# A change to a kernel

A Trainium2 kernel in raw Bass. Each change is traced through the code before it is run; then its result is given, and at the end why.

## The inputs

From the reference program:

~~~python
kernel_name = 'mk_gps_d2_gnn_r8_f0ffe3'
~~~

The reference program's inputs, by name, type and shape:

~~~text
x: float32 [3125, 512]
src: int32 [53125]
dst: int32 [53125]
edge_attr_32: float32 [53125, 32]
edge_attr_4: float32 [53125, 4]
L0_gnn_Wk: float32 [512, 512]
L0_gnn_bk: float32 [512]
L0_gnn_Wq: float32 [512, 512]
L0_gnn_bq: float32 [512]
L0_gnn_Wv: float32 [512, 512]
L0_gnn_bv: float32 [512]
L0_gnn_Wff: float32 [512, 512]
L0_gnn_bff: float32 [512]
L0_mix_qkv_w: float32 [1536, 512]
L0_mix_qkv_b: float32 [1536]
L0_mix_out_w: float32 [512, 512]
L0_mix_out_b: float32 [512]
L0_mix_ln_gamma: float32 [512]
L0_mix_ln_beta: float32 [512]
L0_ffn_Wg: float32 [512, 8]
L0_ffn_bg: float32 [8]
L0_ffn_W1: float32 [8, 512, 256]
L0_ffn_b1: float32 [8, 256]
L0_ffn_W2: float32 [8, 256, 512]
L0_ffn_b2: float32 [8, 512]
L1_gnn_W_pre0: float32 [128, 128]
L1_gnn_b_pre0: float32 [128]
L1_gnn_W_pre1: float32 [128, 128]
L1_gnn_W_nd0: float32 [128, 128]
L1_gnn_b_nd0: float32 [128]
L1_gnn_W_nd1: float32 [128, 128]
L1_gnn_W_g1: float32 [256, 256]
L1_gnn_b_g1: float32 [256]
L1_gnn_W_g2: float32 [256, 256]
L1_gnn_b_g2: float32 [256]
L1_gnn_W_f1: float32 [32, 32]
L1_gnn_W_f2: float32 [32, 512]
L1_gnn_W_s1: float32 [384, 32]
L1_gnn_W_s2: float32 [32, 512]
L1_gnn_W_o0: float32 [128, 128]
L1_gnn_b_o0: float32 [128]
L1_gnn_W_o1: float32 [128, 128]
L1_mix_W_qkv: float32 [1536, 512]
L1_mix_W_proj: float32 [512, 512]
L1_mix_b_proj: float32 [512]
L1_ffn_Wg: float32 [512, 16]
L1_ffn_bg: float32 [16]
L1_ffn_We: float32 [16, 512, 512]
L1_ffn_be: float32 [16, 512]
~~~

## The kernel

This version passes the check below. Parts that the changes do not touch are left out, as marked.

~~~python
from contextlib import ExitStack
import concourse.bass as bass
from concourse import mybir
F32 = mybir.dt.float32
I32 = mybir.dt.int32
I16 = mybir.dt.int16
BF16 = mybir.dt.bfloat16
F16 = mybir.dt.float16
ALU = mybir.AluOpType
ACT = mybir.ActivationFunctionType
AX = mybir.AxisListType.X
RMAX = bass.bass_isa.ReduceOp.max
P = 128
N = 3125
D = 512
NT = -(-N // P)
NP = NT * P
E = 53125
EU = 16
ET = -(-E // (P * EU)) * EU
EB = ET // EU
EH = EU // 2
# ... lines 23 to 31 left out
QF = 256
# ... lines 33 to 36 left out
HID = 32
STATS = 7
ST = (ET * P + NT * (P - 1)) // P
SB = 20
SN = ST // SB
SQ = SB // 4
SS = SB // 2
# ... lines 44 to 54 left out
DW = 3 * P + HID
SW = 3 * P + D
def need(eng, sem, value):
    if isinstance(value, int) and value <= 0:
        return
    eng.wait_ge(sem, value)
# ... lines 61 to 73 left out
class Stage:
# ... lines 75 to 84 left out
    def sb(self, name, shape, dt=F32):
        return self.ctx.enter_context(self.nc.sbuf_tensor(f"{self.name}_{name}", shape, dt))
    def ps(self, name, shape, dt=F32):
        return self.ctx.enter_context(self.nc.psum_tensor(f"{self.name}_{name}", shape, dt))
    def sem(self, name):
        self.sems.append(self.nc.alloc_semaphore(name=f"{self.name}_{name}"))
        return self.sems[-1]
class Steps:
    def __init__(self, eng, sem, per_pass):
        self.eng, self.sem, self.per_pass, self.base, self.k = eng, sem, per_pass, 0, 0
# ... lines 95 to 103 left out
def norm_factors(vec, s_step, at, keep, tmp, eps=1e-5):
# ... lines 105 to 124 left out
def clear_sums(act, s_z, zero, acc, width):
    rows = acc[1].rearrange("(p r) w -> p (r w)", p=P)
# ... lines 127 to 174 left out
def sort_keys(vec, s_k, s_key, s_cnt, sort, keep):
# ... lines 176 to 212 left out
        cols = slice(SORT_W * c, SORT_W * (c + 1))
# ... lines 214 to 219 left out
    def rows(c):
        cols = slice(SORT_W * c, SORT_W * (c + 1))
# ... lines 222 to 243 left out
def front0(nc, io, keep):
    with Stage(nc, "f0") as s:
        sort = keep.sort
        W = s.sb("w", [P, KC, 3 * D])
        bias, bq, bkv = s.sb("bias", [P, 3, D]), s.sb("bq", [P, KC]), s.sb("bkv", [P, 2, D])
# ... lines 249 to 252 left out
        rows, xin = s.sb("rows", [P, 3, D]), s.sb("xin", [P, 2, D])
# ... lines 254 to 263 left out
        s_w, s_wm = [s.sem(f"weights{k}") for k in range(3)], [s.sem(f"mixer_weights{k}") for k in range(3)]
# ... lines 265 to 282 left out
        with nc.Block() as block:
            @block.sync
            def _(sp):
# ... lines 286 to 321 left out
                def queries(i):
                    rows = io["att_rows"][0].rearrange("(t p) f -> p t f", p=P)[:, U * i:U * (i + 1), :]
# ... lines 324 to 352 left out
            def _(vec):
# ... lines 354 to 391 left out
                def tables(i):
                    for j in range(U):
# ... lines 394 to 396 left out
                        for w in range(3):
# ... lines 398 to 400 left out
                            vec.tensor_tensor(rows[:, w, :], acc[w][:], bias[:, w, :], ALU.add).then_inc(s_rows, 1)
# ... lines 402 to 444 left out
            def _(act):
                act.wait_ge(s_gb, 32)
                def tables(i):
                    for j in range(U):
# ... lines 449 to 451 left out
                        act.activation(xnT[:, (0, 1, 0, 1, 2)[j], :], tpn[:], ACT.Copy).then_inc(s_xT, 1)
# ... lines 453 to 457 left out
                        for c in range(KC):
                            cols = slice(P * c, P * (c + 1))
                            ins = act.activation(xhT[:, (0, 1, 0, 1, 1)[j], cols], tph[:, cols], ACT.Identity,
                                                 bias=beta[:, c:c + 1], scale=gamma[:, c:c + 1])
                        ins.then_inc(s_xhT, 1)
                passes(act, NB, tables)
                def mix(b):
                    for k in range(2):
                        act.wait_ge(s_y, 2 * b + k + 1)
                        need(act, s_el, 2 * (b - 1) + k + 1)
                        act.activation(e[:, k, :], y[:, k, :], ACT.Relu, scale=-1.0).then_inc(s_e, 1)
                        act.wait_ge(s_e, 4 * b + 2 * k + 1)
                        act.activation(e[:, k, :], e[:, k, :], ACT.Exp, scale=-1.0).then_inc(s_e, 1)
# ... lines 471 to 476 left out
                act.activation(loc_l[:], tph[0:ST // 4, :].rearrange("c (k p) -> c k p", k=4), ACT.Copy).then_inc(s_loc_l, 1)
# ... lines 478 to 480 left out
            def _(pe):
# ... lines 482 to 526 left out
                def queries(b, k, i):
                    pe.wait_ge(s_x[k], 16 * (i + 1))
                    if isinstance(b, int) and b == 0:
                        pe.wait_ge(s_wm[0], 16)
# ... lines 531 to 539 left out
                def row_product(b, k, w, s_read, count):
                    need(pe, s_read, count)
                    if isinstance(b, int) and b == 0:
                        pe.wait_ge(s_wm[w], 16)
# ... lines 544 to 550 left out
                def sums(b, last):
                    pe.wait_ge(s_v, b + 1)
                    pe.wait_ge(s_el, 2 * b + 2)
                    for c in range(KC):
                        cols = slice(P * c, P * (c + 1))
                        ins = pe.matmul(pkv[:, c, 0:P + 1], y[:, 1, cols], v[:, c, :], start=False, stop=last and c % 2 == 1,
                                        skip_group_check=True)
# ... lines 558 to 575 left out
                for k in range(4):
                    ins = pe.transpose(tph[0:ST // 4, P * k:P * (k + 1)], keep.loc[:, ST // 4 * k:ST // 4 * (k + 1)], keep.ident[:])
# ... lines 578 to 585 left out
def scores0(nc, io, keep):
    with Stage(nc, "s0") as s:
        ix = s.sb("ix", [P, SB], I32)
        krow = s.sb("krow", [P, SS, D])
# ... lines 590 to 595 stand in the diff
        s_ix = [s.sem(f"indices{h}") for h in range(2)]
        s_line = [s.sem(f"line{j}") for j in range(SQ)]
# ... lines 598 to 613 stand in the diff
                    for k in range(SB):
                        t = SB * b + k
                        if k % SS == 0:
                            pool.wait_ge(s_ix[k // SS], b + 1)
                        need(pool, s_att, t - SS + 1)
                        pool.indirect_dma_start(
                            krow[:, k % SS, :], None, io["att_rows"][1],
                            bass.IndirectOffsetOnAxis(ap=ix[:, k:k + 1], axis=0),
# ... lines 622 to 624 left out
            def _(vec):
# ... lines 626 to 634 left out
                                      krow[:, k % SS, :].rearrange("p (h d) -> p h d", h=H), AX, ALU.add).then_inc(s_att, 1)
                def body(b):
                    for k in range(SB):
                        t = SB * b + k
# ... lines 639 to 649 stand in the diff
                def equals(b, j):
                    q = SQ * b + j
                    act.wait_ge(s_bc, q + 1)
                    need(act, s_same, q if j == 0 else q - 1)
                    act.activation(away[:, j % 2, :], pd[j % 2][:], ACT.Abs, bias=neg[:]).then_inc(s_away, 1)
                    act.wait_ge(s_away, q + 1)
                    need(act, s_mm, SB * (b - 1) + 4 * (j + 1))
                    act.activation(same[:, j, :], away[:, j % 2, :], ACT.Relu, scale=-1.0, bias=1.0).then_inc(s_same, 1)
                indices(0, 0)
                def body(b):
                    for j in range(SQ):
                        equals(b, j)
                        if j == 1:
# ... lines 663 to 672 stand in the diff
                    need(pe, s_away, q if j == 0 else q - 1)
                    pe.matmul(pd[j % 2][:], ones1[:], line[:, j, :], start=True, stop=True).then_inc(s_bc, 1)
                def expand(b, j, node):
                    later = None
                    pe.wait_ge(s_same, SQ * b + j + 1)
                    for a in range(4):
# ... lines 679 to 683 left out
                        if a == 1 and t + 4 < ST:
                            later = owned(nc, mybir.EngineType.PE, keep, SQ * b + j + 1)
                    return later
                node = owned(nc, mybir.EngineType.PE, keep, 0)
                spread(0, 0)
                for q in range(ST // 4):
# ... lines 690 to 695 stand in the diff
        empty = s.sb("empty", [P, ST])
        s_m, s_all, s_b, s_exp, s_t = (s.sem(n) for n in ("max", "max_all", "shift", "exps", "steps"))
        flat = keep.att[:].rearrange("p t h -> p (t h)")
        with nc.Block() as block:
# ... lines 700 to 704 left out
            def _(act):
                act.wait_ge(s_b, 1)
                act.activation(flat, flat, ACT.Exp, bias=m[:, 2:3], scale=DH ** -0.5).then_inc(s_exp, 1)
# ... lines 708 to 717 left out
def messages0(nc, io, keep):
    with Stage(nc, "m0") as s:
# ... lines 720 to 723 left out
        pm = [s.ps(f"pm{k}", [P, 2 * D]) for k in range(4)]
# ... lines 725 to 728 left out
        with nc.Block() as block:
# ... lines 730 to 746 left out
            def _(vec):
                vec.memset(keep.acc[:], 0.0).then_inc(s_clear, 1)
                vec.wait_ge(s_clear, 1)
                def message(b, k):
                    t = SB * b + k
                    vec.wait_ge(s_g[k % SS], 16 * (2 * b + k // SS + 1))
                    rows = by_head(vrow[:, k % SS, :])
                    weights = keep.att[:, bass.ds(t, 1), :].rearrange("p t h -> p (t h)")
                    vec.tensor_tensor(rows, rows, over_head(weights), ALU.mult).then_inc(s_msg, 1)
                def add(t, k, node):
                    vec.wait_ge(s_mm, t + 1)
                    need(vec, s_add, t)
                    vec.tensor_tensor(keep.acc[:, node, :], keep.acc[:, node, :], pm[k % 4][:, 0:ACCW], ALU.add).then_inc(s_add, 1)
# ... lines 760 to 771 left out
            def _(act):
                act.wait_ge(s_num, 16)
                def indices(b, h):
                    need(act, s_mm, SB * (b - 1) + SS * (h + 1))
                    act.activation(ix[:, SS * h:SS * (h + 1)], keep.slot[:, bass.ds(SB * b + SS * h, SS), 0], ACT.Copy).then_inc(s_ix[h], 1)
                def equals(b, j):
# ... lines 778 to 784 left out
                    act.activation(same[:, j], away[:, j % 2], ACT.Relu, scale=-1.0, bias=1.0).then_inc(s_same, 1)
# ... lines 786 to 795 left out
            def _(pe):
                def body(b):
                    for k in range(SB):
                        t = SB * b + k
                        if k % 4 == 0:
                            pe.wait_ge(s_same, SQ * b + k // 4 + 1)
# ... lines 802 to 816 left out
        ins = pe.transpose(bank[:, P * c:P * (c + 1)], kv[:, c, 0:P], ident[:])
# ... lines 818 to 820 left out
        cols = slice(P * c, P * (c + 1))
        ins = pe.matmul(bank[:, cols], ksum[:, c, :], q[:, cols], start=True, stop=True)
# ... lines 823 to 827 left out
def merge0(nc, io, keep):
    with Stage(nc, "g0") as s:
# ... lines 830 to 835 left out
        s_w, s_extra, s_bias, s_res = s.sem("weights"), s.sem("output_biases"), s.sem("bias_sum"), s.sem("with_biases")
# ... lines 837 to 840 left out
        with nc.Block() as block:
# ... lines 842 to 898 left out
            def _(act):
                act.dma_start(w_out[:], io["w_out0"].rearrange("(c p) n -> p c n", p=P)).then_inc(s_w, 16)
                act.dma_start(W[:], io["w_ff"].rearrange("(c p) n -> p c n", p=P)).then_inc(s_w, 16)
                def normalizers(i, j):
# ... lines 903 to 905 left out
                    act.activation(zq[:, n % 2, :], pn[n % 2][:], ACT.Copy, bias=1e-8).then_inc(s_zq, 1)
                def turned(i, j):
# ... lines 908 to 910 left out
                    act.activation(aT[:, j, :], tpa[n % 2][:], ACT.Copy).then_inc(s_aT, 1)
                act.wait_ge(s_kv, 1)
                act.activation(kvT[:], pk[1][:], ACT.Copy).then_inc(s_kvT, 1)
                normalizers(0, 0)
                turned(0, 0)
                for c in range(KC):
                    act.wait_ge(s_kw, c + 1)
                    act.activation(kvw[:, c, :], pk[c % 2][:], ACT.Copy).then_inc(s_kvw, 1)
# ... lines 919 to 926 left out
            def _(pe):
# ... lines 928 to 940 left out
                turn_kv(pe, keep.kv, keep.ident, pk[1]).then_inc(s_kv, 1)
# ... lines 942 to 981 left out
def gates0(nc, io, keep):
    with Stage(nc, "r0") as s:
# ... lines 984 to 996 left out
        padded, rows = s.sb("padded", [P, NX0], I32), s.sb("rows", [P, 2, NT], I32)
# ... lines 998 to 1007 left out
        s_w, s_up, s_xn, s_tp, s_xT, s_l, s_lT, s_g, s_e, s_v = (s.sem(n) for n in (
            "weights", "constants", "normed", "transposed", "xT", "logits", "logitsT", "turned", "exps", "steps"))
# ... lines 1010 to 1193 left out
def experts0(nc, io, keep):
    with Stage(nc, "e0") as s:
        FC = QF // P
        RX, RY = 6, 4
        xrow, xT = s.sb("xrow", [P, RX, D]), s.sb("xT", [P, 2, D])
        pre, hid, hT = (s.sb(n, [P, 2, QF]) for n in ("pre", "hid", "hT"))
        y = s.sb("y", [P, RY, D])
        tp, py = ([s.ps(f"{n}{k}", [P, D]) for k in range(2)] for n in ("tp", "py"))
        ph, tg = ([s.ps(f"{n}{k}", [P, D]) for k in range(2)] for n in ("ph", "tg"))
        zero = s.sb("zero", [P, 2 * D])
        count, lower, spare = s.sb("count", [P, ET]), s.sb("lower", [P, P]), s.sb("spare", [P, 1])
        line, junk = s.sb("line", [P, 2, EH, P], I16), s.sb("junk", [P, 2, P])
        go, leads = s.sb("go", [P, 2, ET]), s.sb("leads", [P, ET], I32)
        s_low, s_cnt, s_lead, s_lead_out = (s.sem(n) for n in ("lower", "counts", "lead_steps", "leads_out"))
        s_line = [s.sem(f"line{k}") for k in range(2)]
        s_zero, s_z = s.sem("zero"), s.sem("sums_cleared")
        s_x, s_out = ([s.sem(f"{n}{k}") for k in range(r)] for n, r in (("gathered", RX), ("row_out", RY)))
        s_tp, s_xT, s_h, s_pre, s_hid, s_tg, s_hT, s_mm, s_y = (s.sem(n) for n in (
            "transposed", "xT", "hidden", "biased", "gelus", "gelusT", "hT", "products", "rows"))
        with nc.Block() as block:
# ... lines 1214 to 1278 left out
            def _(act):
                def turned(n):
# ... lines 1281 to 1303 left out
            def _(pe):
# ... lines 1305 to 1312 left out
                def hidden(n):
# ... lines 1314 to 1345 left out
def tables1(nc, io, keep):
    with Stage(nc, "t1") as s:
# ... lines 1348 to 1357 left out
        srow, drow = s.sb("srow", [P, U, D]), s.sb("drow", [P, U, DW])
# ... lines 1359 to 1361 left out
        s_w, s_wab = s.sem("weights"), s.sem("folded")
# ... lines 1363 to 1376 left out
        with nc.Block() as block:
            @block.sync
            def _(sp):
# ... lines 1380 to 1387 left out
                def body(i):
# ... lines 1389 to 1392 left out
                    sp.dma_start(by_d[:, U * i:U * (i + 1), :], drow[:]).then_inc(s_rout, 16)
                    sp.dma_start(by_s[:, U * i:U * (i + 1), 0:3 * P], drow[:, :, 0:3 * P]).then_inc(s_rout, 16)
# ... lines 1395 to 1491 left out
            def _(act):
# ... lines 1493 to 1499 left out
                def turned(i):
                    need(act, s_xout, 16 * U * (i - 1))
                    need(act, s_x1, i - 1)
                    for j in range(U):
                        act.wait_ge(s_tp, U * i + j + 1)
                        act.activation(xT[:, i % 2, :, P * j:P * (j + 1)], tp[j % 2][:].rearrange("p (c n) -> p c n", c=KC),
                                       ACT.Copy).then_inc(s_xT, 1)
# ... lines 1507 to 1509 left out
                def norms(i):
                    act.wait_ge(s_sum, 2 * (i + 1))
                    need(act, s_g1, 4 * i)
                    act.activation(n1[:], sq[:, 0, :], ACT.Sqrt, scale=1.0 / 3.0).then_inc(s_n1, 1)
                def residuals(i):
                    act.wait_ge(s_v, NORM * (i + 1))
                    for j in range(U):
                        n = U * i + j
                        act.wait_ge(s_xn, n + 1)
                        act.activation(keep.X[:, n, :], keep.X[:, n, :], ACT.Identity, bias=resid[:, 1, n:n + 1],
                                       scale=resid[:, 0, n:n + 1]).then_inc(s_res, 1)
# ... lines 1521 to 1526 left out
                def body(i):
                    need(act, s_pr, U * i)
                    for h in range(2):
                        act.wait_ge(s_p0, 2 * i + h + 1)
                        act.activation(p0[:, HW * h:HW * (h + 1)], pr[h][:, 0:HW], ACT.Identity, bias=b_pre0[:]).then_inc(s_p0T, 1)
                    need(act, s_g2, 4 * i)
                    for k in range(4):
                        f, h = k // 2, k % 2
                        act.wait_ge(s_g1, 4 * i + k + 1)
                        act.activation(g1[:, f, HW * h:HW * (h + 1)], pg[k][:, 0:HW], ACT.Silu,
                                       bias=b_g[:, 0, f:f + 1]).then_inc(s_g1T, 1)
                    need(act, s_rout, ROUT * i)
                    for j in range(U):
                        act.wait_ge(s_pr, U * i + j + 1)
                        act.activation(drow[:, j, :], pr[j % 2][:, 0:DW], ACT.Copy).then_inc(s_drow, 1)
                    need(act, s_nd, U * i)
                    for k in range(4):
                        f, h = k // 2, k % 2
                        act.wait_ge(s_g2, 4 * i + k + 1)
                        act.activation(g2[:, f, HW * h:HW * (h + 1)], pg[k][:, 0:HW], ACT.Identity,
                                       bias=b_g[:, 1, f:f + 1]).then_inc(s_g2T, 1)
# ... lines 1548 to 1556 left out
            def _(pe):
# ... lines 1558 to 1571 left out
                def hidden(i):
# ... lines 1573 to 1580 left out
                def destinations(i):
                    pe.wait_ge(s_p0T, 2 * (i + 1))
                    for j in range(U):
# ... lines 1584 to 1589 left out
                        pe.matmul(pr[j % 2][:, 3 * P:DW], p0[:, cols], w_s[:, 0, :], start=True, stop=True).then_inc(s_pr, 1)
# ... lines 1591 to 1612 left out
                for i in range(NB):
                    scalars(i)
                    hidden(i)
# ... lines 1616 to 1620 left out
def edges1(nc, io, keep):
    with Stage(nc, "m1") as s:
        S, R, B = 12, 4, 4
# ... lines 1624 to 1633 stand in the diff
        ksum, z = s.sb("ksum", [P, KC, H]), key[0:H, 0:P]
        two, extra = s.sb("two", [2, P]), s.sb("extra", [2, D])
# ... lines 1636 to 1655 stand in the diff
        s_prod, s_ip, s_ipT, s_h, s_soft, s_hid, s_wm, s_wf, s_w2, s_xs, s_st, s_same, s_msg, s_seg, s_row = (s.sem(n) for n in (
            "pair_products", "inner", "innerT", "hidden_sums", "soft_steps", "hidden", "weight_products", "factors", "edge_weights", "scaled",
            "steps", "same", "messages", "sums", "rows"))
# ... lines 1659 to 1664 stand in the diff
            "mixer_products", "queries", "keys", "values", "kv_sums", "kv"))
        DV = 6
        PX = 4
# ... lines 1668 to 1671 left out
        def slot(b, k):
            return (EU * b + k) // SLOTS, k % SLOTS
        def at(b, k):
            if isinstance(b, int) and not 0 <= EU * b + k < ET:
                return None
            return b + k // EU, k % EU
        with nc.Block() as block:
            @block.sync
            def _(sp):
                def line_in(g):
# ... lines 1682 to 1690 stand in the diff
                    else:
                        sp.wait_ge(s_px, PX * (min(m - 2, NT - 1)) + 2)
                        need(sp, s_pq, m - 2 - NT + 1)
                    n, cols = m % NT, slice(DH2 * h, DH2 * (h + 1))
                    sp.dma_start(xT[:, m % 2, cols], io["xhT"][n][:, cols]).then_inc(s_x[m % 2], 16)
                sp.dma_start(ig[:].rearrange("p k t -> p (k t)"), io["gather_ix"][:, :]).then_inc(s_ig, 16)
                sp.dma_start(il[:], io["lead_ix1"][:, :]).then_inc(s_il, 16)
                groups, ahead = ET // B, SLOTS // B
# ... lines 1699 to 1710 stand in the diff
                    if g == ahead * (NT + 3) + 1:
                        sp.wait_ge(s_px, PX * NT)
                        sp.dma_start(heads, io["heads"][:, :]).then_inc(s_heads, 16)
            @block.gpsimd
            def _(pool):
                def gather(b, k):
                    t = EU * b + k
                    need(pool, s_msg, t - S + 1)
                    need(pool, s_h, 4 * b + k // 4 - 1)
                    for n, row, table in ((0, drow[:, k % SD, :], io["drow"]), (1, srow[:, (EU * b + k) % S, :], io["srow"])):
                        pool.indirect_dma_start(
                            row, None, table,
                            bass.IndirectOffsetOnAxis(ap=ig[:, n, t:t + 1], axis=0),
# ... lines 1724 to 1743 left out
                for b in range(EB):
                    body(b)
                scatter(EB - 1, EU - 3)
                scatter(EB - 1, EU - 2)
                scatter(EB - 1, EU - 1)
                for r in range(R):
                    pool.wait_ge(s_add[r], 16 * (ET // R))
            @block.vector
            def _(vec):
                vec.memset(val[:, :, P:P + 1], 1.0).then_inc(s_val, 1)
# ... lines 1754 to 1762 stand in the diff
                def pair(b, k):
                    vec.wait_ge(s_g[(EU * b + k) % S], 32 * ((EU * b + k) // S + 1))
                    vectors = drow[:, k % SD, 0:3 * P]
                    vec.tensor_tensor(vectors, vectors, srow[:, (EU * b + k) % S, 0:3 * P], ALU.mult).then_inc(s_prod, 1)
                def hidden(b, k):
                    q = 4 * b + k // B
                    vec.wait_ge(s_soft, 3 * (q + 1))
                    need(vec, s_wm, B * (q - 1))
                    vec.scalar_tensor_tensor(hid[:, k // B % 2, :], ph[:], 0.0, soft[:], ALU.max, ALU.add).then_inc(s_hid, 1)
                def equals(b, k):
                    q = 4 * b + k // B
                    vec.wait_ge(s_line[q % G], 16 * (q // G + 1))
                    need(vec, s_seg, B * (q - 1))
# ... lines 1776 to 1778 left out
                def message(b, k):
                    t, par = EU * b + k, k % 2
# ... lines 1781 to 1788 left out
                    vec.tensor_tensor(ws, pws[par][:], ws, ALU.mult).then_inc(s_w2, 1)
# ... lines 1790 to 1804 left out
                    vec.tensor_tensor(msgs[:, 0:P], msgs[:, 0:P], dot[:, par, :], ALU.add).then_inc(s_msg, 1)
                    st.end()
                def mixer(b, k):
# ... lines 1808 to 1825 left out
                    if n is not None and j == 2:
                        vec.wait_ge(s_pq, n + 1)
                        vec.tensor_scalar(q[:], px[:], 0.0, DH ** -0.5, ALU.max, ALU.add).then_inc(s_q, 1)
# ... lines 1829 to 1831 left out
                    if n is not None and j == 5:
                        vec.wait_ge(s_ps, n + 1)
                        vec.tensor_tensor(q[:], q[:], px[:], ALU.mult).then_inc(s_qd, 1)
# ... lines 1835 to 1846 left out
                def residual(n):
# ... lines 1848 to 1851 left out
                    vec.tensor_tensor(vectors, vectors, px[:, P:D].rearrange("p (c u) -> p c u", c=3), ALU.add).then_inc(s_x1, 1)
                def kv_sums(n, part):
# ... lines 1854 to 1856 left out
                    vec.tensor_tensor(kvs[:, chunks, :], kvs[:, chunks, :],
                                      px[:, 0:width * (P + 1)].rearrange("p (c n) -> p c n", c=width), ALU.add).then_inc(s_kvs, 1)
# ... lines 1859 to 1864 left out
                def body(b):
                    for k in range(EU):
                        if there := at(b, k + PAIR):
                            pair(*there)
                        if k % B == 1 and (there := at(b, k + 3)):
                            equals(*there)
                        message(b, k)
                        if k % B == 2 and (there := at(b, k + 2)):
                            hidden(*there)
                        mixer(b, k)
                for b in range(EB):
                    body(b)
                residual(NT - 1)
                vec.wait_ge(s_x1, NT)
# ... lines 1879 to 1893 stand in the diff
                    need(act, s_msg, t - 1)
                    act.activation(xs[:, par, :], srow[:, (EU * b + k) % S, 3 * P:SW], ACT.Copy, scale=sh[:, t, 0:1])
                    for c in range(3):
                        ins = act.activation(xd[:, par, P * c:P * (c + 1)], srow[:, (EU * b + k) % S, P * (4 + c):P * (5 + c)], ACT.Copy,
                                             scale=sh[:, t, 1 + c:2 + c])
                    ins.then_inc(s_xs, 1)
                def factor(b, k):
                    t, par = EU * b + k, k % 2
                    act.wait_ge(s_wm, t + 1)
                    act.activation(w[:, par, :], pwf[par][:], ACT.Copy).then_inc(s_wf, 1)
                def turn(b, k):
                    q = 4 * b + k // B
# ... lines 1906 to 1911 stand in the diff
                    need(act, s_hid, q)
                    act.activation(soft[:], ph[:], ACT.Abs).then_inc(s_soft, 1)
                    act.wait_ge(s_soft, 3 * q + 1)
                    act.activation(soft[:], soft[:], ACT.Exp, scale=-1.0).then_inc(s_soft, 1)
                    act.wait_ge(s_soft, 3 * q + 2)
                    act.activation(soft[:], soft[:], ACT.Ln, scale=0.5, bias=0.5).then_inc(s_soft, 1)
                def rows(b, k):
                    t = EU * b + k
                    act.wait_ge(s_seg, t + 1)
                    need(act, s_add[k % R], 16 * (EU // R * b + k // R))
                    act.activation(out[:, k % R, :], pm[:], ACT.Copy).then_inc(s_row, 1)
                def mixer(b, k):
                    h, j = slot(b, k)
                    n = kv_node(h)
                    if n is not None and j == 6:
                        act.wait_ge(s_px, PX * n + 2)
                        act.wait_ge(s_val, n + 1)
                        act.activation(val[:, :, 0:P], px[:].rearrange("p (c n) -> p c n", c=KC), ACT.Copy).then_inc(s_val, 1)
                    if h == FOLD and j == 3:
                        act.wait_ge(s_turn, 1)
                        act.activation(kvT[:], px[:], ACT.Copy).then_inc(s_kvT, 1)
                    c = SLOTS * (h - FOLD) + j - 5
                    if 0 <= c < KC:
                        act.wait_ge(s_kw, c + 1)
                        act.activation(kvw[:, c, :], px[:], ACT.Copy).then_inc(s_kvw, 1)
                    n = q_node(h)
                    if n is not None and j == 4:
                        act.wait_ge(s_pn, n + 1)
                        need(act, s_ps, n)
                        act.activation(z, px[0:H, 0:P], ACT.Copy, bias=1e-6).then_inc(s_zq, 1)
# ... lines 1942 to 1962 left out
            def _(pe):
# ... lines 1964 to 1973 left out
                def mixer(b, k):
# ... lines 1975 to 1994 left out
                    if n is not None and j == 0:
                        pe.wait_ge(s_kvs, 2 * n + 2)
                        pe.matmul(px[:, 0:P + 1], key[:, 3 * P:D], val[:, 3, :], start=True, stop=True).then_inc(s_px, 1)
                    if h == FOLD and j == 2:
                        pe.wait_ge(s_kv, 2)
                        turn_kv(pe, kvs, keep.ident, px).then_inc(s_turn, 1)
                    if h == FOLD and j >= 4:
# ... lines 2002 to 2006 left out
                        pe.matmul(px[:], kvT[:, P * c:P * (c + 1)], w_p[:, c, :], start=True, stop=True).then_inc(s_kw, 1)
# ... lines 2008 to 2010 left out
                def rows(n, chunks, first):
# ... lines 2012 to 2016 left out
                def query(n, j):
# ... lines 2018 to 2035 left out
                    elif j == 5:
# ... lines 2037 to 2039 left out
                        for c in range(KC):
                            ins = pe.matmul(px[:, P * c:P * (c + 1)], heads[:, P * c:P * (c + 1)], z, start=True, stop=True)
                        ins.then_inc(s_ps, 1)
                    elif j in (6, 7):
                        if j == 6:
# ... lines 2045 to 2048 left out
                            pe.matmul(px[:], two[:], extra[:], start=True, stop=False)
                        for c in (2 * (j - 6), 2 * (j - 6) + 1):
                            ins = pe.matmul(px[:], q[:, P * c:P * (c + 1)], kvw[:, c, :], start=False, stop=c == KC - 1)
                        if j == 7:
                            ins.then_inc(s_po, 1)
# ... lines 2054 to 2074 stand in the diff
                    pe.wait_ge(s_msg, t + 1)
                    need(pe, s_row, t)
                    pe.matmul(pm[:], same[:, k // B % 2, k % B, :], msg[:, k % 2, :], start=True, stop=True).then_inc(s_seg, 1)
                for k in range(B):
                    inner(0, k)
                hidden(0, 0)
                for k in range(B, PAIR - 1):
                    inner(0, k)
                weights(0, 0)
                def body(b):
                    for k in range(EU):
# ... lines 2086 to 2097 left out
def merge1(nc, io, keep):
    with Stage(nc, "g1") as s:
# ... lines 2100 to 2102 left out
        s_w = s.sem("weights")
# ... lines 2104 to 2106 left out
        with nc.Block() as block:
            @block.sync
            def _(sp):
                def body(i):
                    for j in range(U):
                        n = U * i + j
                        need(sp, s_ta, n - U + 1)
                        rows = bass.ds(n * P, P)
                        sp.dma_start(a0[:, j, :], io["acc1"][0][rows, :]).then_inc(s_in[j], 16)
                        sp.dma_start(a1[:, j, :], io["acc1"][1][rows, :]).then_inc(s_in[j], 16)
# ... lines 2117 to 2144 left out
            def _(act):
                act.dma_start(w_o0[:], io["w_o0"][:, :]).then_inc(s_w, 16)
                act.dma_start(w_o1[:], io["w_o1"][:, :]).then_inc(s_w, 16)
                def turned(i, j):
# ... lines 2149 to 2151 left out
                    act.activation(aT[:, j, :], tpa[n % 2][:], ACT.Copy).then_inc(s_aT, 1)
# ... lines 2153 to 2185 left out
def route1(nc, io, keep):
    with Stage(nc, "r1") as s:
        xn, xT = s.sb("xn", [P, U, D]), s.sb("xT", [P, U, D])
        sums = s.sb("sums", [P, NT, KC])
        wg, bg, order = s.sb("wg", [P, KC, NX1]), s.sb("bg", [P, NX1]), s.sb("order", [P, NX1])
# ... lines 2191 to 2193 left out
        s_w, s_f, s_xn, s_tp, s_xT, s_sum, s_mean, s_l, s_st, s_e = (s.sem(n) for n in (
            "weights", "valid_factors", "normed", "transposed", "xT", "sums", "mean", "logits", "steps", "exps"))
        s_out = [s.sem(f"xT_out{j}") for j in range(U)]
        with nc.Block() as block:
            @block.sync
            def _(sp):
# ... lines 2200 to 2202 left out
                def body(i):
                    for j in range(U):
                        sp.wait_ge(s_xT, U * i + j + 1)
                        sp.dma_start(io["xhT"][U * i + j], xT[:, j, :]).then_inc(s_out[j], 16)
                passes(sp, NB, body)
                for j in range(U):
                    sp.wait_ge(s_out[j], 16 * NB)
            @block.scalar
            def _(act):
                def body(i):
                    for j in range(U):
# ... lines 2214 to 2217 left out
                        act.activation(xT[:, j, :], tp[j % 2][:], ACT.Copy).then_inc(s_xT, 1)
                passes(act, NB, body)
                act.wait_ge(s_st, 4)
                act.activation(l[:], l[:], ACT.Exp).then_inc(s_e, 1)
# ... lines 2222 to 2283 left out
def linear1(nc, io, keep):
    with Stage(nc, "l1") as s:
# ... lines 2286 to 2288 left out
        s_w, s_mm, s_y, s_o = s.sem("weights"), s.sem("products"), s.sem("biased"), s.sem("rows")
        s_x = [s.sem(f"xT_in{j}") for j in range(U)]
        s_out = [s.sem(f"out{j}") for j in range(U)]
        with nc.Block() as block:
# ... lines 2293 to 2330 left out
            def _(act):
                def body(i):
                    for j in range(U):
                        n = U * i + j
                        act.wait_ge(s_o, n + 1)
                        rows = N - P * (NT - 1) if last_tile(n) else P
                        act.dma_start(io["out"][bass.ds(P * n, rows), :], out[0:rows, j, :]).then_inc(s_out[j], 16)
                passes(act, NB, body)
                for j in range(U):
                    act.wait_ge(s_out[j], 16 * NB)
class Kept:
    pass
def program(nc, io, stop=99):
    with Stage(nc, "keep") as s:
        keep = Kept()
        keep.X = s.sb("x", [P, NT, D])
        keep.ident = s.sb("ident", [P, P])
        keep.stats = s.sb("stats", [P, NT, 6])
        keep.mean, keep.rstd, keep.rstd2 = (s.sb(n, [P, NT]) for n in ("mean", "rstd", "rstd2"))
        keep.valid = s.sb("valid", [P, NT])
        keep.src = s.sb("src", [P, ET])
# ... lines 2352 to 2400 left out
def layouts(a, np):
    f = np.float32
    pad = ET * P - E
# ... lines 2404 to 2411 left out
    order = np.concatenate([np.arange(P), (P + np.arange(D - P).reshape(P, 3).T).reshape(-1)])
    return {
# ... lines 2414 to 2420 left out
        "empty": np.tile(np.array([0, 2 * P - 1], np.int32), (P, ST)),
# ... lines 2422 to 2448 left out
        "b2": a["L0_ffn_b2"].reshape(1, -1),
        "tokens": np.arange(NP, dtype=f).reshape(NT, P).T,
# ... lines 2451 to 2456 left out
        "b_g": np.stack([cols(a["L1_gnn_b_g1"]), cols(a["L1_gnn_b_g2"])], 1),
        "b_pre0": a["L1_gnn_b_pre0"][:, None],
        "b_nd0": bc(a["L1_gnn_b_nd0"]),
        "w_s1": a["L1_gnn_W_s1"],
# ... lines 2461 to 2467 stand in the diff
        "b_out1": np.stack([a["L1_mix_b_proj"][order], np.pad(a["L1_gnn_b_o0"], (0, D - P))]),
        "w_mix1": a["L1_mix_W_qkv"].T[order],
        "w_proj": a["L1_mix_W_proj"].T[:, order],
        "wg1": a["L1_ffn_Wg"],
        "bg1": bc(a["L1_ffn_bg"]),
        "order": bc(np.arange(NX1, dtype=f)),
# ... lines 2474 to 2476 left out
SCRATCH = {
    "xhT": [NT, P, D],
    "qT": [NT, P, D],
    "xn": [NP, D],
# ... lines 2481 to 2486 stand in the diff
          for name, v in arrays.items()}
    for name, shape in SCRATCH.items():
        io[name] = nc.dram_tensor(f"mid_{name}", shape, F32, kind="Internal").ap()
    for name, count, shape in (("att_rows", 3, [NP, D]), ("acc1", NACC, [ACCR, D])):
        io[name] = [nc.dram_tensor(f"mid_{name}{k}", shape, F32, kind="Internal").ap() for k in range(count)]
# ... lines 2492 to 2496 left out
def kernel(**inputs):
    import numpy as np
# ... lines 2499 to 2506 left out
~~~

## The check

Each version is built for the chip and then run in the instruction-level simulator with its race detector on. The run must end, and the outputs must be finite and agree with the reference within bounds. A version can fail by a data race, a semaphore race, a deadlock, NaN or inf, wrong values, a read of memory that it has not written, or a refusal by the build. The simulator fills memory that was never written with NaN and refuses most reads of bytes that still belong to an earlier tile.

## Change 1, to the kernel above

~~~diff
--- before.py
+++ after.py
@@ -590,6 +590,9 @@
         line, ones1 = s.sb("line", [1, SQ, D], BF16), s.sb("ones1", [1, P], BF16)
         away, same = s.sb("away", [P, 2, D]), s.sb("same", [P, SQ, D])
         neg = s.sb("neg", [P, 1])
+        w_f1, attr = s.sb("w_f1", [P, HID]), s.sb("attr", [P, 2, D])
+        soft, hid = s.sb("soft", [P, D]), s.sb("hid", [P, 2, D])
+        pf = s.ps("pf", [P, D])
         pq = [s.ps(f"pq{k}", [P, D]) for k in range(5)]
         pd = [s.ps(f"pd{k}", [P, D]) for k in range(2)]
         s_const, s_neg = s.sem("constants"), s.sem("node_numbers")
@@ -598,16 +601,39 @@
         s_g = [s.sem(f"gathered{k}") for k in range(SS)]
         s_bc, s_away, s_same, s_mm, s_prod, s_att = (s.sem(n) for n in (
             "destinations", "distances", "same", "expanded", "edge_products", "scores"))
+        s_wf1, s_pf, s_soft, s_hid = (s.sem(n) for n in ("hidden_weights", "hidden_sums", "soft_steps", "hidden"))
+        s_attr, s_out = ([s.sem(f"{n}{k}") for k in range(2)] for n in ("attributes", "hidden_out"))
+        STEP = 16
+        def step(t, late):
+            i, k = divmod(t - late, STEP)
+            return i if k == 0 and 0 <= i < EB else None
         with nc.Block() as block:
             @block.sync
             def _(sp):
                 sp.dma_start(neg[:], io["neg"][:, :]).then_inc(s_neg, 16)
                 lines = io["loc_l"].rearrange("(q a) p -> q (a p)", a=4)
+                def attributes(i):
+                    need(sp, s_pf, i - 1)
+                    sp.dma_start(attr[:, i % 2, :], io["attr"][i]).then_inc(s_attr[i % 2], 16)
+                def hidden_out(i):
+                    sp.wait_ge(s_hid, i + 1)
+                    sp.dma_start(io["hid_f"][i], hid[:, i % 2, :]).then_inc(s_out[i % 2], 16)
                 def body(b):
                     for j in range(SQ):
                         need(sp, s_bc, SQ * (b - 1) + j + 1)
                         sp.dma_start(line[:, j, :], lines[bass.ds(SQ * b + j, 1), :]).then_inc(s_line[j], 16)
+                        t = 4 * (SQ * (b - 1) + j)
+                        if (i := step(t, 0)) is not None and i + 2 < EB:
+                            attributes(i + 2)
+                        if (i := step(t, 16)) is not None:
+                            hidden_out(i)
+                for j in range(4):
+                    sp.dma_start(w_f1[HID * j:HID * (j + 1), :], io["w_f1"][:, :]).then_inc(s_wf1, 16)
+                attributes(0)
+                attributes(1)
                 written_out(SN, body)
+                for k in range(2):
+                    sp.wait_ge(s_out[k], 16 * (EB // 2))
             @block.gpsimd
             def _(pool):
                 def body(b):
@@ -639,11 +665,24 @@
                         product(b, k)
                         if not (isinstance(t, int) and t == 0):
                             score(t - 1, (k - 1) % SB)
+                        if (i := step(t, 8)) is not None:
+                            vec.wait_ge(s_soft, 3 * (i + 1))
+                            need(vec, s_out[i % 2], 16 * (i // 2))
+                            vec.scalar_tensor_tensor(hid[:, i % 2, :], pf[:], 0.0, soft[:], ALU.max, ALU.add).then_inc(s_hid, 1)
                 written_out(SN, body)
                 score(ST - 1, SB - 1)
             @block.scalar
             def _(act):
+                act.preload_act_table_set("natural_log_exp_and_others")
                 act.wait_ge(s_neg, 16)
+                def soften(i):
+                    act.wait_ge(s_pf, i + 1)
+                    need(act, s_hid, i)
+                    act.activation(soft[:], pf[:], ACT.Abs).then_inc(s_soft, 1)
+                    act.wait_ge(s_soft, 3 * i + 1)
+                    act.activation(soft[:], soft[:], ACT.Exp, scale=-1.0).then_inc(s_soft, 1)
+                    act.wait_ge(s_soft, 3 * i + 2)
+                    act.activation(soft[:], soft[:], ACT.Ln, scale=0.5, bias=0.5).then_inc(s_soft, 1)
                 def indices(b, h):
                     need(act, s_att, SB * (b - 1) + SS * (h + 1))
                     act.activation(ix[:, SS * h:SS * (h + 1)], keep.slot[:, bass.ds(SB * b + SS * h, SS), 0], ACT.Copy).then_inc(s_ix[h], 1)
@@ -663,10 +702,21 @@
                             indices(b, 1)
                         if j == 3 and not (isinstance(b, int) and b == SN - 1):
                             indices(b + 1, 0)
+                        if (i := step(4 * (SQ * b + j), 4)) is not None:
+                            soften(i)
                 written_out(SN, body)
             @block.tensor
             def _(pe):
                 pe.wait_ge(s_const, 1)
+                def first_layer(i):
+                    if i == 0:
+                        pe.wait_ge(s_wf1, 64)
+                    pe.wait_ge(s_attr[i % 2], 16 * (i // 2 + 1))
+                    need(pe, s_hid, i)
+                    for k in range(4):
+                        rows = slice(HID * k, HID * (k + 1))
+                        ins = pe.matmul(pf[rows, :], w_f1[rows, :], attr[rows, i % 2, :], start=True, stop=True)
+                    ins.then_inc(s_pf, 1)
                 def spread(b, j):
                     q = SQ * b + j
                     pe.wait_ge(s_line[j], 16 * (b + 1))
@@ -690,6 +740,8 @@
                     if q + 1 < ST // 4:
                         spread((q + 1) // SQ, (q + 1) % SQ)
                     node = expand(q // SQ, q % SQ, node)
+                    if (i := step(4 * q, 0)) is not None:
+                        first_layer(i)
 def weights0(nc, io, keep):
     with Stage(nc, "w0") as s:
         m = s.sb("m", [P, 3])
@@ -1624,10 +1676,10 @@
         SD = EH
         GATHER, PAIR = 10, 8
         BW = B * P
-        w_c, w_f1, w_2 = s.sb("w_c", [P, HID]), s.sb("w_f1", [HID, HID]), s.sb("w_2", [2 * HID, D])
+        w_c, w_s2, w_f2 = s.sb("w_c", [P, HID]), s.sb("w_s2", [P, D]), s.sb("w_f2", [P, D])
         sh = s.sb("sh", [P, ET, 4])
         W, half = s.sb("w_mix", [P, KC, 3 * D]), s.sb("half", [P, 2])
-        G, GA, DH2 = 4, 3, D // 2
+        G, DH2 = 4, D // 2
         SLOTS, FOLD = EU // 2, NT + 1
         xT, q, key = s.sb("xT", [P, 2, D]), s.sb("q", [P, D]), s.sb("key", [P, D])
         val, kvs = s.sb("val", [P, KC, P + 1]), keep.kv
@@ -1636,20 +1688,20 @@
         w_p, kvw, kvT = W[:, :, D:2 * D], W[:, :, 2 * D:3 * D], key
         heads = val[:].rearrange("p c n -> p (c n)")[0:H, 0:D]
         ig, il = s.sb("ig", [P, 2, ET], I32), s.sb("il", [P, ET], I32)
-        attr = s.sb("attr", [HID, GA, BW])
+        hid_f = s.sb("hid_f", [P, 2, D])
         line = s.sb("line", [P, G, B, P], I16)
         srow, drow = s.sb("srow", [P, S, SW]), s.sb("drow", [P, SD, DW])
-        ipT = s.sb("ipT", [P, BW])
-        soft, hid = s.sb("soft", [2 * HID, BW]), s.sb("hid", [2 * HID, 2, BW])
+        ipT, near = s.sb("ipT", [P, BW]), s.sb("near", [P, P])
+        soft, hid = s.sb("soft", [P, P]), s.sb("hid", [P, 2, P])
         w = s.sb("w", [P, 2, D])
         xs, xd = s.sb("xs", [P, 2, D]), s.sb("xd", [P, 2, 3 * P])
         dot, x0w = s.sb("dot", [P, 2, P]), s.sb("x0w", [P, 2, P])
         msg, same, out = s.sb("msg", [P, 2, D]), s.sb("same", [P, 2, B, P]), s.sb("out", [P, R, D])
-        pip, ph, pm, px = s.ps("pip", [P, D]), s.ps("ph", [2 * HID, D]), s.ps("pm", [P, D]), s.ps("px", [P, D])
+        pip, ph, pm, px = s.ps("pip", [P, D]), s.ps("ph", [P, P]), s.ps("pm", [P, D]), s.ps("px", [P, D])
         pws, pwf = ([s.ps(f"{n}{k}", [P, D]) for k in range(2)] for n in ("pws", "pwf"))
         s_w, s_pre = s.sem("weights"), s.sem("prepared")
         s_ig, s_il = s.sem("gather_ix"), s.sem("lead_ix")
-        s_line, s_attr = ([s.sem(f"{n}{g}") for g in range(r)] for n, r in (("line", G), ("attributes", GA)))
+        s_line, s_hf = ([s.sem(f"{n}{g}") for g in range(r)] for n, r in (("line", G), ("hidden_f", 2)))
         s_x = [s.sem(f"xT_in{k}") for k in range(2)]
         s_g = [s.sem(f"gathered{k}") for k in range(S)]
         s_add = [s.sem(f"added{k}") for k in range(R)]
@@ -1659,6 +1711,7 @@
         s_mixw, s_half, s_extra, s_wp, s_heads = (s.sem(n) for n in ("mixer_weights", "half", "output_biases", "output_weights", "heads"))
         s_kvT, s_kvw, s_zq, s_rq, s_ps, s_qd, s_x1 = (s.sem(n) for n in (
             "kvT", "folded_weights", "normalizers", "inverses", "inverses_spread", "queries_divided", "x"))
+        s_near = s.sem("receiver_sums")
         s_two, s_pq, s_pn, s_po, s_turn, s_kw = (s.sem(n) for n in (
             "ones", "query_products", "head_sums", "output_products", "kv_turned", "folded"))
         s_px, s_q, s_key, s_val, s_kvs, s_kv = (s.sem(n) for n in (
@@ -1682,9 +1735,9 @@
                     need(sp, s_same, g - G + 1)
                     mine = io["src_lines"][BW * g:BW * (g + 1)].partition_broadcast(P)
                     sp.dma_start(line[:, g % G].rearrange("p t n -> p (t n)"), mine).then_inc(s_line[g % G], 16)
-                def attr_in(g):
-                    need(sp, s_h, g - GA + 1)
-                    sp.dma_start(attr[:, g % GA, :], io["attr"][:, BW * g:BW * (g + 1)]).then_inc(s_attr[g % GA], 16)
+                def hidden_in(b):
+                    need(sp, s_wm, EU * (b - 1))
+                    sp.dma_start(hid_f[:, b % 2, :], io["hid_f"][b]).then_inc(s_hf[b % 2], 16)
                 def node_in(m, h):
                     if m < NT:
                         need(sp, s_px, PX * (m - 2) + 2)
@@ -1699,12 +1752,15 @@
                 for g in range(groups + G):
                     if g < groups:
                         line_in(g)
-                        attr_in(g)
+                        if g == 0:
+                            hidden_in(0)
                     h, part = g // ahead - 1, g % ahead
                     if kv_node(h) is not None:
                         node_in(kv_node(h), part)
                     if q_node(h) is not None:
                         node_in(NT + q_node(h), part)
+                    if g % 4 == 3 and g // 4 + 1 < EB:
+                        hidden_in(g // 4 + 1)
                     if g == ahead * (NT + 2) + 1:
                         sp.wait_ge(s_px, PX * (NT - 1) + 1)
                         sp.dma_start(w_p, io["w_proj"].rearrange("(c p) n -> p c n", p=P)).then_inc(s_wp, 16)
@@ -1754,9 +1810,9 @@
                 vec.memset(two[:], 1.0).then_inc(s_two, 1)
                 vec.memset(ksum[:], 0.0).then_inc(s_two, 1)
                 vec.memset(kvs[:], 0.0).then_inc(s_kvs, 1)
-                vec.wait_ge(s_w, 80)
+                vec.wait_ge(s_w, 160)
                 vec.tensor_scalar(w_c[:], w_c[:], 1.0 / 3.0, None, ALU.mult).then_inc(s_pre, 1)
-                w_dot = w_2[HID:2 * HID, 3 * P:D]
+                w_dot = w_f2[:, 3 * P:D]
                 vec.tensor_scalar(w_dot, w_dot, 3.0 ** -0.5, None, ALU.mult).then_inc(s_pre, 1)
                 vec.wait_ge(s_pre, 2)
                 st = Steps(vec, s_st, DV)
@@ -1879,15 +1935,15 @@
             @block.scalar
             def _(act):
                 act.dma_start(w_c[:], io["w_s1"][2 * P:3 * P, :]).then_inc(s_w, 16)
-                act.dma_start(w_f1[:], io["w_f1"][:, :]).then_inc(s_w, 16)
-                act.dma_start(w_2[0:HID, :], io["w_s2"][:, :]).then_inc(s_w, 16)
-                act.dma_start(w_2[HID:2 * HID, :], io["w_f2"][:, :]).then_inc(s_w, 16)
+                for n in range(4):
+                    act.dma_start(w_s2[HID * n:HID * (n + 1), :], io["w_s2"][:, :]).then_inc(s_w, 16)
+                    act.dma_start(w_f2[HID * n:HID * (n + 1), :], io["w_f2"][:, :]).then_inc(s_w, 16)
                 act.dma_start(sh[:], io["sh"].rearrange("p (t k) -> p t k", k=4)).then_inc(s_w, 16)
                 act.dma_start(W[:], io["w_mix1"].rearrange("(c p) n -> p c n", p=P)).then_inc(s_mixw, 16)
                 act.dma_start(half[:], io["half"][:, :]).then_inc(s_half, 16)
                 act.dma_start(extra[:], io["b_out1"][:, :]).then_inc(s_extra, 16)
                 act.preload_act_table_set("natural_log_exp_and_others")
-                act.wait_ge(s_w, 80)
+                act.wait_ge(s_w, 160)
                 def scaled(b, k):
                     t, par = EU * b + k, k % 2
                     act.wait_ge(s_g[(EU * b + k) % S], 32 * ((EU * b + k) // S + 1))
@@ -1906,6 +1962,8 @@
                     act.wait_ge(s_ip, B * (q + 1))
                     need(act, s_h, q)
                     act.activation(ipT[:], pip[:], ACT.Copy).then_inc(s_ipT, 1)
+                    act.activation(near[:].rearrange("p (n c) -> p n c", n=B), drow[:, k % SD:k % SD + B, 3 * P:DW],
+                                   ACT.Copy).then_inc(s_near, 1)
                 def soften(b, k):
                     q = 4 * b + k // B
                     act.wait_ge(s_h, q + 1)
@@ -2054,21 +2112,20 @@
                 def hidden(b, k):
                     q = 4 * b + k // B
                     pe.wait_ge(s_ipT, q + 1)
-                    pe.wait_ge(s_attr[q % GA], 16 * (q // GA + 1))
                     need(pe, s_hid, q)
-                    pe.matmul(ph[0:HID, :], w_c[:], ipT[:], start=True, stop=False)
-                    pe.matmul(ph[HID:2 * HID, :], w_f1[:], attr[:, q % GA, :],
-                              start=True, stop=True)
                     for n in range(B):
-                        ins = pe.matmul(ph[0:HID, P * n:P * (n + 1)], drow[:, (k + n) % SD, 3 * P:DW], keep.ident[:],
-                                        start=False, stop=n == B - 1)
-                    ins.then_inc(s_h, 1)
+                        pe.matmul(ph[HID * n:HID * (n + 1), :], w_c[:], ipT[:, P * n:P * (n + 1)], start=True, stop=False,
+                                  skip_group_check=True)
+                    pe.wait_ge(s_near, q + 1)
+                    pe.matmul(ph[:], near[:], keep.ident[:], start=False, stop=True, skip_group_check=True).then_inc(s_h, 1)
                 def weights(b, k):
-                    t, par, cols = EU * b + k, k // B % 2, slice(P * (k % B), P * (k % B + 1))
+                    t, par, cols = EU * b + k, k // B % 2, slice(P * (k // B), P * (k // B + 1))
+                    lanes, turned = (slice(HID * n, HID * (n + 1)) for n in (k % B, (k + 2) % B))
                     pe.wait_ge(s_hid, 4 * b + k // B + 1)
+                    pe.wait_ge(s_hf[b % 2], 16 * (b // 2 + 1))
                     need(pe, s_w2, t - 1)
-                    pe.matmul(pws[k % 2][:], hid[0:HID, par, cols], w_2[0:HID, :], start=True, stop=True)
-                    pe.matmul(pwf[k % 2][:], hid[HID:2 * HID, par, cols], w_2[HID:2 * HID, :], start=True, stop=True).then_inc(s_wm, 1)
+                    pe.matmul(pws[k % 2][:], hid[lanes, par, :], w_s2[lanes, :], start=True, stop=True)
+                    pe.matmul(pwf[k % 2][:], hid_f[turned, b % 2, cols], w_f2[turned, :], start=True, stop=True).then_inc(s_wm, 1)
                 def sums(b, k):
                     t = EU * b + k
                     pe.wait_ge(s_same, 4 * b + k // B + 1)
@@ -2461,7 +2518,8 @@
         "w_s2": a["L1_gnn_W_s2"],
         "w_f1": a["L1_gnn_W_f1"],
         "w_f2": a["L1_gnn_W_f2"],
-        "attr": np.pad(a["edge_attr_32"], ((0, pad), (0, 0))).T,
+        "attr": np.roll(np.pad(a["edge_attr_32"], ((0, pad), (0, 0))).reshape(EB, 4, 4, P, HID), 2, axis=2)
+                  .transpose(0, 2, 4, 1, 3).reshape(EB, P, D),
         "sh": np.pad(a["edge_attr_4"], ((0, pad), (0, 0))).reshape(ET, P, 4).transpose(1, 0, 2).reshape(P, ET * 4),
         "w_o0": a["L1_gnn_W_o0"],
         "w_o1": a["L1_gnn_W_o1"],
@@ -2481,6 +2539,7 @@
     "ys": [XS * P, D],
     "srow": [NP, SW],
     "drow": [NP, DW],
+    "hid_f": [EB, P, D],
 }
 def tensors(nc, arrays):
     io = {name: nc.dram_tensor(f"in_{name}", v.shape, mybir.dt.from_np(v.dtype), kind="ExternalInput").ap()
~~~

### Trace

1. Hunks in order.
- scores0 buffers: w_f1, attr [P,2,D], soft, hid, PSUM pf.
- scores0 semaphores s_wf1, s_pf, s_soft, s_hid, s_attr[2], s_out[2]; `step`; SP loads and stores.
- scores0 vector `hid`, scalar `soften`, PE `first_layer` and its call.
- edges1 declarations: w_s2, w_f2, hid_f, near; soft, hid and ph become P columns wide; s_hf, s_near.
- edges1 SP: `hidden_in` replaces `attr_in`.
- edges1 vector: wait 160, w_dot now in w_f2.
- edges1 scalar: nine weight loads plus sh, and the near copy.
- edges1 PE: `hidden`, `weights`.
- Host "attr" layout, and scratch hid_f.

2. Constants. ET = 416, EB = 26, ST = 440, SN = 22, SQ = 5. `step(t, late)` fires at t = 16i+late; the largest is 16·25+16 = 416. SP's t = 4(5(b-1)+j) runs from -20 to 416, so the last store is issued at b=21, j=4. At t=-16, i=-1 is rejected. `step` needs Python integers. The body of `written_out` is left out; the PE loop is a plain range.

3. Space in scores0. PSUM: pq 5, pd 2, pf 1, each 2 KiB, is exactly 8 banks. messages0 has four [P,2D] tensors, also 8 banks, so keep holds no PSUM. SBUF grows by about 10 KiB; keep is partly left out, so no total can be formed.

4. Is attr overwritten too early? `need(sp, s_pf, i - 1)` for load i means first_layer(i-2), the last reader of that slot, is done. first_layer(i) waits `16 * (i // 2 + 1)`; loads i and i+2 are never in flight together on one semaphore. w_f1 has four loads and a wait of 64. Closed.

5. Are pf, soft and hid ordered? PE needs s_hid ≥ i before writing pf again. Vector increments s_hid after waiting s_soft ≥ 3(i+1), which covers scalar's Abs read. soft is rewritten only after s_hid ≥ i. hid slot i%2 waits s_out ≥ 16(i//2), so store i-2 has landed. The final wait is 16·13 = 208 on each semaphore, matching 13 stores. Scalar and vector never read pf together.

6. Can scores0 deadlock? For i=1: PE issues first_layer(1) at q=4, after expand(4). Scalar softens at q=5 (t=20), after equals(5), whose s_bc comes from spread(5), issued before first_layer(1). Vector consumes at t=24. Scalar's `indices(b + 1, 0)` at q=5b+3 needs s_att = 20b+10; any vector stop at 16i+8 ≤ 20b+10 depends on soften at q=4i+1 ≤ 5b+1, earlier on scalar. indices(b,1) at q=5b+1 needs 20b, and gives 4i+1 ≤ 5b-1. SP stops for hidden_out(i) at t=16i+16, having already issued line 4i+9, while vector needs only expand(4i+2). At i=25, t=416 the same holds. Closed.

7. first_layer puts tiles (32k,32k) into one bank. Could they collide? The outputs are four different quadrants. The Trainium skill's PSUM page measures the row-tile collision for one bank × quadrant and says different quadrants may be accessed together, though it also quotes a vendor guide that bars different row tiles from one bank at once. The measured rule favours the write. Starts at 96 are listed as legal on the skill's TensorE page. `start=True` clears only its own quadrant's bits. Closed, with some residual risk.

8. Layout. Host index [b, g, n, p, h] is tile 16b+4g+n. Roll by 2 on n puts tile n on lane (n+2)%4; the transpose gives row 32·lane+h, column 128g+p. `weights` uses lane `(k + 2) % B` and columns `P * (k // B)`. For k=5: lane 3, columns 128 to 255; tile n=1, g=1 lies there. It matches, and relu(x)+ln(0.5·exp(-|x|)+0.5) is the formula edges1 uses.

9. hidden in edges1. w_c.T @ ipT for tile n goes to quadrant n with start=True on all 128 columns. Then near.T @ ident adds near[p, 32n+c] to ph[32n+c, p], with bits set by the first four matmuls. Each quadrant is accumulated once. These four use all rows, so they are only column tiles of one bank, which is allowed.

10. near. Scalar reads drow slots k%8 to k%8+3. The callers of `turn` are left out; vector's hidden(k+2 at k%4==2) and PE's hidden(0,0) use multiples of 4, giving slots 0 or 4. Has the gather landed? `act.wait_ge(s_ip, B * (q + 1))` follows inner, which consumes what pair made after s_g. May a gather overwrite? It needs s_h ≥ q-1, so hidden(q-2) is done, and that waited s_near. near is rewritten after `need(act, s_h, q)`. The columns 3P:DW are disjoint from pair's writes. Closed.

11. Weights. Loads: 1 + 8 + 1 = 10, so 160 on s_w; both printed waits are 160. PE's opening waits are left out, but weights reads hid, which vector makes only after `vec.wait_ge(s_pre, 2)`, so w_s2 and the scaled w_f2 have landed. hidden's ipT rests on pair, after the same wait. The scaling touches each lane once.

12. hid_f. Load b waits s_wm ≥ 16(b-1), all of b-2 read. Load 1 is at g=3; load 2 at g=7 waits 16; load 25 at g=99. PE waits `16 * (b // 2 + 1)`. Does SP blocking starve PE? At g=7 lines 0 to 7 and nodes 0 and 1 are already issued, and tile 15 needs no more. At g=55 load 14 waits for tile 207, and w_p is issued after it; the fold products begin near tile 213, so PE is not yet waiting. DRAM hid_f was fully stored by the wait of step 5.

13. pws and pwf now come from row tiles k%4 and (k+2)%4 into different banks. pws[0] is reused two tiles later only after s_w2 ≥ t-1, whose product read both pws and the factor from pwf. Closed.

14. Space in edges1. SBUF: w_f1/w_2 become w_s2/w_f2 (+1920 bytes), attr to hid_f (-2048), near +512, soft -1536, hid -3072: smaller. PSUM: ph is now 512 bytes a partition, between pip and pm. If the allocator packs by bytes, pm would cross a bank; the Trainium skill does not say how raw tensors are placed, and no printed line shows it. This stays open and is no finding.

15. Forecast. No printed line yields a race, lost count or wrong index. The riskiest new access is scalar's read of drow, closed by `need(pool, s_h, 4 * b + k // 4 - 1)` through s_near. The remaining doubt is build acceptance: ph's smaller bank footprint and tiles at 96. A pass is the likelier result.

Verdict before the run: it passes the check (chance of passing: 69 in 100).

### Result

The version passed the check. It also gave the right result on a Trainium2 chip.

## Why change 1 passed

A near version failed with a data race:

~~~text
RaceCondition: Single-core race (core 0)
WRITE(mid_hid_f) without proper synchronization with prior op WRITE(mid_hid_f) that updates s0_hidden_out1 to 208, but this WRITE only waited on s0_hidden_out1 >= 192 since its last clear or decrement (416 increments before that are not counted). Both are SDMA packets (numbered per (queue, engine) ring, over the whole run, in the order their producers registered them): prior is packets on HWDGE queue of SP (qSPDynamicHW) engines 0,1,2,3,4,5,6,7,8,9,10,11,12,13,14,15 (#322 on engine 0); current is packets on HWDGE queue of SP (qSPDynamicHW) engines 0,1,2,3,4,5,6,7,8,9,10,11,12,13,14,15 (#323 on [cut]
[cut]
~~~

From that version to this one:

~~~diff
--- before.py
+++ after.py
@@ -633,5 +633,4 @@
                 attributes(1)
                 written_out(SN, body)
-                hidden_out(EB - 1)
                 for k in range(2):
                     sp.wait_ge(s_out[k], 16 * (EB // 2))
@@ -1756,6 +1755,4 @@
                         if g == 0:
                             hidden_in(0)
-                        if g % 4 == 1 and g // 4 + 1 < EB:
-                            hidden_in(g // 4 + 1)
                     h, part = g // ahead - 1, g % ahead
                     if kv_node(h) is not None:
@@ -1763,4 +1760,6 @@
                     if q_node(h) is not None:
                         node_in(NT + q_node(h), part)
+                    if g % 4 == 3 and g // 4 + 1 < EB:
+                        hidden_in(g // 4 + 1)
                     if g == ahead * (NT + 2) + 1:
                         sp.wait_ge(s_px, PX * (NT - 1) + 1)
~~~

The near version broke at the tail of the hidden-layer stores in `scores0`. The SP loop runs with `t = 4 * (SQ * (b - 1) + j)`, so at b = 21, j = 4 it reaches 416 = 16·25 + 16. There `step(t, 16)` gives 25, and `hidden_out(25)` is the last store. Every block from 0 to 25 is then stored once: 13 stores on each `s_out` semaphore, which `sp.wait_ge(s_out[k], 16 * (EB // 2))` covers at 208.

The near version also called `hidden_out(EB - 1)` after the loop. That writes `io["hid_f"][25]` a second time. Its only wait, `sp.wait_ge(s_hid, i + 1)`, was already met, and the vector engine's `need(vec, s_out[i % 2], 16 * (i // 2))` reached only 192. The message agrees: the prior write raises `s0_hidden_out1` to 208, and the later one had only 192 behind it.

The rule comes from the message and from the Trainium skill's DMA page: two DMAs on one queue are not ordered, and only the full completion count shows that the first has landed. Both stores carry the same bytes, yet the checker still refuses the unordered pair. In the passing version the second store does not exist. The other lines that differ move the `hidden_in` calls in `edges1` from the trips with `g % 4 == 1` to those with `g % 4 == 3`, behind that trip's `node_in`; they only load from `hid_f`, so they are no part of the pair of writes in the message, and no run shown here tells whether that move was needed as well.

The trace in hindsight. The forecast was right. Step 2 decided it by placing the last store at b=21, j=4, and step 5 by counting 13 stores against 208. 

Steps 2, 10, 11 and 14 leaned on left-out lines (`written_out`, the callers of `turn`, PE's opening waits, PSUM placement). The result settles that the smaller `ph` and the tiles starting at 96 build and run. The right result on the chip also settles step 7's residual doubt for this kernel's diagonal tiles in one bank.

To carry over. When software-pipelined DMA stores are issued inside a loop with a lag, compute the index issued on the last trip before adding or omitting a tail call. A repeated store to the same DRAM block must be ordered after the first store has landed, for example by a wait on the first store's full count before the repeated one is issued.
